# A change to a kernel

A Trainium2 kernel in raw Bass. Each change is traced through the code before it is run; then its result is given, and at the end why.

## The inputs

The reference program's inputs, by name, type and shape:

~~~text
L0_attn_hidden: float32 [4, 1024, 128]
L0_attn_Wk: float32 [32, 128]
L0_attn_Wv: float32 [32, 128]
L0_attn_Wq: float32 [32, 128]
L0_attn_Wo: float32 [128, 32]
L0_attn_ckw: float32 [32, 4]
L0_attn_ckb: float32 [32]
L0_attn_cvw: float32 [32, 4]
L0_attn_cvb: float32 [32]
L0_attn_cqw: float32 [32, 4]
L0_attn_cqb: float32 [32]
L0_attn_mW1: float32 [32, 32]
L0_attn_mW2: float32 [32, 32]
L0_attn_aW: float32 [32, 128]
L0_attn_ab: float32 [32]
L0_attn_eW: float32 [32, 128]
L0_attn_eb: float32 [32]
L0_attn_tW: float32 [32, 128]
L0_attn_tb: float32 [32]
L0_attn_norm_g: float32 [128]
L0_attn_gW: float32 [128, 128]
L0_attn_gb: float32 [128]
L0_ffn_Wqkv: float32 [6, 128, 3072]
L0_ffn_q_scale: float32 [6, 64]
L0_ffn_k_scale: float32 [6, 64]
L0_ffn_Wo: float32 [6, 1024, 128]
L0_ffn_ln_g: float32 [6, 128]
L0_ffn_ln_b: float32 [6, 128]
L0_ffn_W1: float32 [6, 128, 682]
L0_ffn_b1: float32 [6, 682]
L0_ffn_W2: float32 [6, 341, 128]
L0_ffn_b2: float32 [6, 128]
~~~

## The kernel

This version passes the check below. Parts that the changes do not touch are left out, as marked.

~~~python
from contextlib import ExitStack
import numpy as np
import concourse.bass as bass
from concourse import mybir
ALU = mybir.AluOpType
ACT = mybir.ActivationFunctionType
AX = mybir.AxisListType
F32 = mybir.dt.float32
BF16 = mybir.dt.bfloat16
P = 128
LN_EXP = "natural_log_exp_and_others"
SIGMOID = "sigmoid_and_others"
GELU = "gelu_and_others"
def transformer(nc, x_mid, Wqkv, q_scale, k_scale, Wo, ln_g, ln_b, W1, b1, W2, b2,
                rotary, masks, ident_in, center_in, out, DEPTH=6):
    DIM = Wqkv.shape[1]
    INNER = Wo.shape[1]
    DH = q_scale.shape[1]
    HEADS = INNER // DH
    PAIRS = HEADS // 2
    HALF = DH // 2
    B = 4
    WIN = P // B
    NW = x_mid.shape[1] // DIM
    S = NW * WIN
    HC = W2.shape[2] // DIM
    LAYERS = DEPTH
    TILES = LAYERS * NW
# ... lines 29 to 31 left out
    with ExitStack() as ctx:
        def sb(name, shape, dt=F32):
            return ctx.enter_context(nc.sbuf_tensor(name, shape, dt))
        def sem(name):
            return nc.alloc_semaphore(name)
        XS = sb("XS", [P, B, S + 1])
# ... lines 38 to 40 left out
        wo = sb("wo", [P, 2, PAIRS * DIM])
# ... lines 42 to 46 left out
        ident = sb("ident", [P, P])
# ... lines 48 to 50 left out
        maskb = sb("maskb", [P, 3 * PAIRS * 2 * WIN], BF16)
        R0 = ctx.enter_context(nc.psum_tensor("R0", [P, 1024], F32))
        R2 = ctx.enter_context(nc.psum_tensor("R2", [P, 1024], F32))
        R4 = ctx.enter_context(nc.psum_tensor("R4", [P, 1024], F32))
# ... lines 55 to 66 left out
def prep(nc, e):
    (XS, MS, w1, b1c, b2c, qks, ident, ones, identb, maskb, R0, R2, b6) = (e[k] for k in (
        "XS", "MS", "w1", "b1c", "b2c", "qks", "ident", "ones", "identb", "maskb", "R0", "R2", "b6"))
    DIM, DH, HALF, NW, HC, LAYERS, PAIRS, WIN, B = (e[k] for k in ("DIM", "DH", "HALF", "NW", "HC", "LAYERS", "PAIRS", "WIN", "B"))
# ... lines 71 to 73 left out
    with ExitStack() as ctx:
        def sb(name, shape, dt=F32):
            return ctx.enter_context(nc.sbuf_tensor(name, shape, dt))
# ... lines 77 to 89 left out
        banks = [R0[:, 0:512], R0[:, 512:1024], R2[:, 0:512], R2[:, 512:1024]]
        @block.tensor
        def _(pe):
            pe.wait_ge(s_in, 16 * 7)
            for g in range(GROUPS):
# ... lines 95 to 97 left out
                for j in range(G):
                    w = G * g + j
                    mm = pe.transpose(banks[g % 4][:, j * P:(j + 1) * P], X[:, w * DIM:(w + 1) * DIM], ident[:, :])
# ... lines 101 to 110 left out
        def _(act):
            for g in range(GROUPS):
                act.wait_ge(t_mm, g + 1)
                dst = XS[64:128, :, g * G * WIN + 1:(g + 1) * G * WIN + 1].rearrange("p b (w i) -> p w b i", w=G)
                act.activation(dst, spread(banks[g % 4], slice(64, 128), g), ACT.Copy).then_inc(t_up, 1)
# ... lines 116 to 123 left out
        def _(dve):
            dve.memset(XS[64:128, :, 0:1], 0.0)
            dve.memset(MS[64:128, :, 0:1], 0.0)
            for g in range(GROUPS):
                dve.wait_ge(t_mm, g + 1)
                dst = XS[0:64, :, g * G * WIN:(g + 1) * G * WIN].rearrange("p b (w i) -> p w b i", w=G)
                dve.tensor_copy(dst, spread(banks[g % 4], slice(0, 64), g)).then_inc(t_lo, 1)
            dve.wait_ge(s_in, 16 * 7)
            dve.tensor_copy(identb[:, :], ident[:, :])
            dve.tensor_copy(maskb[:, :].rearrange("p (m c k) -> p m c k", m=3, c=PAIRS),
                            maskf[:, :, :].unsqueeze(2).to_broadcast([P, 3, PAIRS, 2 * WIN]))
# ... lines 135 to 139 left out
def loads(nc, e, d):
    tab, wqkv, wo, w1, w2, b2c, qks, ident, center = (e[k] for k in (
        "tab", "wqkv", "wo", "w1", "w2", "b2c", "qks", "ident", "center"))
    DIM, DH, HALF, LAYERS = (e[k] for k in ("DIM", "DH", "HALF", "LAYERS"))
    X, lng, lnb, b1r, maskf, x_in, s_in, w1_in, m_in = (d[k] for k in (
        "X", "lng", "lnb", "b1r", "maskf", "x_in", "s_in", "w1_in", "m_in"))
    with ExitStack() as ctx:
        block = ctx.enter_context(nc.Block())
        @block.sync
        def _(sp):
            sp.dma_start(X[:, :], e["x_mid"]).then_inc(x_in, 16)
            sp.dma_start(ident[:, :], e["ident_in"]).then_inc(s_in, 16)
# ... lines 152 to 172 left out
def layer_norm(nc, e, X, resid, tag):
    DIM, NW = e["DIM"], e["NW"]
# ... lines 175 to 177 left out
    with ExitStack() as ctx:
        def sb(name, shape, dt=F32):
            return ctx.enter_context(nc.sbuf_tensor(name, shape, dt))
# ... lines 181 to 263 left out
        if resid is None and e["x_ready"] is not None:
            @block.gpsimd
            def _(pool):
                pool.wait_ge(done, GROUPS)
                pool.sem_inc(e["x_ready"], NW)
def finish(nc, e):
    XS, ident, R0, R2 = (e[k] for k in ("XS", "ident", "R0", "R2"))
    DIM, NW, WIN = (e[k] for k in ("DIM", "NW", "WIN"))
    G = 4
    GROUPS = NW // G
    with ExitStack() as ctx:
        X = ctx.enter_context(nc.sbuf_tensor("X", [P, NW * DIM], F32))
        x_tile = ctx.enter_context(nc.sbuf_tensor("x_tile", [P, 2, P], F32))
        gathered = nc.alloc_semaphore("f_gathered")
        t_mm = nc.alloc_semaphore("f_mm")
        t_ev = nc.alloc_semaphore("f_ev")
        banks = [R0[:, 0:512], R0[:, 512:1024], R2[:, 0:512], R2[:, 512:1024]]
        with nc.Block() as block:
            @block.vector
            def _(dve):
                for w in range(NW):
                    if w >= 2:
                        dve.wait_ge(t_mm, w - 1)
                    xv = x_tile[:, w % 2, :].rearrange("p (b i) -> p b i", i=WIN)
                    dve.tensor_copy(xv[0:64], lower(XS, w)).then_inc(gathered, 1)
                    dve.tensor_copy(xv[64:128], upper(XS, w)).then_inc(gathered, 1)
            @block.tensor
            def _(pe):
                for w in range(NW):
                    g, j = w // G, w % G
                    if j == 0 and g >= 4:
                        pe.wait_ge(t_ev, g - 3)
                    pe.wait_ge(gathered, 2 * w + 2)
                    pe.transpose(banks[g % 4][:, j * P:(j + 1) * P], x_tile[:, w % 2, :], ident[:, :]).then_inc(t_mm, 1)
            @block.scalar
            def _(act):
                for g in range(GROUPS):
                    act.wait_ge(t_mm, G * (g + 1))
                    act.activation(X[:, g * G * DIM:(g + 1) * G * DIM], banks[g % 4][:, :], ACT.Copy).then_inc(t_ev, 1)
        layer_norm(nc, dict(DIM=DIM, NW=NW, out=e["out"], x_ready=None), X, e["x_mid"], "last")
def stream(nc, e):
    (XS, MS, tab, wqkv, wo, w1, w2, b1c, b2c, qks, ident, center, ones, identb, maskb, R0, R2, R4, b6, b7) = (e[k] for k in (
        "XS", "MS", "tab", "wqkv", "wo", "w1", "w2", "b1c", "b2c", "qks", "ident", "center", "ones", "identb", "maskb",
        "R0", "R2", "R4", "b6", "b7"))
    DIM, DH, HALF, NW, HC, LAYERS, PAIRS, WIN, HEADS, INNER, TILES, B = (e[k] for k in (
        "DIM", "DH", "HALF", "NW", "HC", "LAYERS", "PAIRS", "WIN", "HEADS", "INNER", "TILES", "B"))
    QKS, SHIFT = e["QKS"], e["LOG2_SHIFT"]
    wqkv_in, wo_in = e["wqkv_in"], e["wo_in"]
    K2 = 2 * WIN
    HS = PAIRS * K2
    PEEL = 6
    with ExitStack() as ctx:
        def sb(name, shape, dt=F32):
            return ctx.enter_context(nc.sbuf_tensor(name, shape, dt))
        x_tile = sb("xt", [P, 2, P])
        q_squares = sb("q_squares", [P, INNER])
        k_squares = sb("k_squares", [P, INNER])
        q_sums = sb("q_sums", [P, HEADS, 2])
        k_sums = sb("k_sums", [P, HEADS, 2])
        q_clamped = sb("q_clamped", [P, HEADS])
        k_clamped = sb("k_clamped", [P, HEADS])
        q_log = sb("q_log", [P, HEADS])
        k_log = sb("k_log", [P, HEADS])
        q_rnorm = sb("q_rnorm", [P, HEADS])
        k_rnorm = sb("k_rnorm", [P, HEADS])
        normed_q = sb("normed_q", [P, INNER])
        normed_k = sb("normed_k", [P, INNER])
        rotated_q = sb("rotated_q", [P, INNER])
        rotated_k = sb("rotated_k", [P, INNER])
        scaled_tables = sb("scaled_tables", [P, 4 * DH])
        queries_t = sb("queries_t", [P, PAIRS, P])
        keys_t = sb("keys_t", [P, 2, PAIRS, P])
        row_max = sb("row_max", [P, 2, PAIRS])
        probs = sb("probs", [P, PAIRS, 2, K2])
        prob_sum = sb("prob_sum", [P, HEADS])
        inv_prob_sum = sb("inv_prob_sum", [P, HEADS])
        probs_t = sb("probs_t", [P, PAIRS, P])
        values_raw = sb("values_raw", [P, 2, 2, PAIRS * DH])
        values_ring = sb("values_ring", [P, B, PAIRS * DH])
        attn_out = sb("attn_out", [P, INNER])
        attn_out_t = sb("attn_out_t", [P, PAIRS, P])
        centred_squares = sb("centred_squares", [P, P])
        log_var = sb("log_var", [P, P])
        rstd = sb("rstd", [P, P])
        normed_mid = sb("normed_mid", [P, P])
        gate_gelu = sb("gate_gelu", [P, HC, P])
        activated = sb("activated", [P, HC, P])
        eps = sb("eps", [P, 1])
        norm_shift = sb("norm_shift", [P, 1])
        names = ("buffers_cleared keys_cleared weights_ready x_copied x_ready queries_made keys_made values_made "
                 "q_squared k_squared q_summed k_summed q_sums_clamped k_sums_clamped q_logged k_logged "
# ... lines 355 to 361 stand in the diff
        block = ctx.enter_context(nc.Block())
# ... lines 363 to 370 stand in the diff
            for l in range(LAYERS):
                for n in range(l * NW, l * NW + PEEL):
                    body(n, n % 2)
                with eng.Fori(l * NW + PEEL, (l + 1) * NW - 1, 2) as n:
                    body(n, 0, l)
                    body(n + 1, 1, l)
            for n in range(TILES, TILES + PEEL):
                body(n, n % 2)
        def layer(t, l):
            return t // NW if l is None else l
        def window(t, l):
            return t % NW if l is None else t - l * NW
        def here(t, l):
            return l is not None or 0 <= t < TILES
        def wait(eng, name, t, l):
            if l is not None or t >= 0:
                eng.wait_ge(s[name], t + 1)
        @block.tensor
        def _(pe):
            def project(n, par, l, part, region, sig):
                for h in range(2):
                    o = part * INNER + 512 * h
                    mm = pe.matmul(region[:, 512 * h:512 * h + 512], x_tile[:, par, :], wqkv[:, layer(n, l) % 2, o:o + 512],
# ... lines 394 to 401 stand in the diff
                    if l is None and n % NW == 0:
                        pe.wait_ge(s["weights_ready"], n // NW + 1)
                    wait(pe, "x_copied", n, l)
                    wait(pe, "attn_normed", n - 3, l)
                    if not here(n - 3, l):
                        wait(pe, "q_normed", n - 1, l)
                    project(n, par, l, 0, R4, "queries_made")
                if here(n - 3, l):
                    wait(pe, "attn_normed", n - 3, l)
                    if here(n - 1, l):
                        wait(pe, "values_in_sbuf", n - 1, l)
                    else:
                        wait(pe, "attn_in_sbuf", n - 4, l)
                    transposes(R2, attn_out, "attn_transposed")
                if here(n - 5, l):
                    wait(pe, "activations_made", n - 5, l)
                    for c in range(HC):
                        mm = pe.matmul(b7[:, 384:512], w2[:, layer(n - 5, l), c * DIM:(c + 1) * DIM], activated[:, c, :],
                                       start=(c == 0), stop=(c == HC - 1))
                    mm.then_inc(s["ffn_projected"], 1)
                if here(n - 1, l):
                    wait(pe, "q_rotated", n - 1, l)
                    wait(pe, "variance_logged", n - 4, l)
                    if not here(n - 4, l):
                        wait(pe, "maxima_subtracted", n - 2, l)
                    transposes(R0, rotated_q, "q_transposed")
                if here(n, l):
                    wait(pe, "attn_in_sbuf", n - 3, l)
                    if not here(n - 3, l):
                        wait(pe, "values_in_sbuf", n - 1, l)
                    project(n, par, l, 1, R2, "keys_made")
                if here(n - 3, l):
                    wait(pe, "attn_in_sbuf", n - 3, l)
                    wait(pe, "mid_normed", n - 4, l)
                    for p in range(PAIRS):
                        mm = pe.matmul(b6[:, 0:P], wo[:, layer(n - 3, l) % 2, p * DIM:(p + 1) * DIM], attn_out_t[:, p, :],
                                       start=(p == 0), stop=(p == PAIRS - 1))
                    mm.then_inc(s["attn_projected"], 1)
                if here(n - 1, l):
                    wait(pe, "k_rotated", n - 1, l)
                    wait(pe, "q_in_sbuf", n - 1, l)
                    transposes(R0, rotated_k, "k_transposed")
                if here(n - 4, l):
                    wait(pe, "mid_normed", n - 4, l)
                    wait(pe, "x_ready", n - 5, l)
                    for c in range(HC):
                        mm = pe.matmul(b7[:, c * P:(c + 1) * P], w1[:, layer(n - 4, l), (HC + c) * P:(HC + c + 1) * P], normed_mid[:, :],
                                       start=True, stop=True)
                    mm.then_inc(s["gate_made"], 1)
                if here(n - 2, l):
                    wait(pe, "exps_made", n - 2, l)
                    if here(n, l):
                        wait(pe, "q_normed", n, l)
                    else:
                        wait(pe, "attn_normed", n - 3, l)
                    transposes(R4, probs[:, :, :, :].rearrange("p c a k -> p (c a k)"), "probs_transposed")
                if here(n - 1, l):
                    wait(pe, "k_in_sbuf", n - 1, l)
                    if l is None and (n - 1) % NW == 0:
                        pe.wait_ge(s["keys_cleared"], (n - 1) // NW + 1)
                    m = 2 - par if l is not None or (n - 1) % NW else 0
                    for a in range(2):
                        pe.matmul(R0[:, a * HS:(a + 1) * HS], identb[:, :], maskb[:, m * HS:(m + 1) * HS],
                                  start=True, stop=False, skip_group_check=True)
                    for p in range(PAIRS):
                        for a in range(2):
                            q = slice(64 * a, 64 * a + 64)
                            for b in range(B):
                                t = slice(b * WIN, (b + 1) * WIN)
                                mm = pe.matmul(R0[t, a * HS + p * K2:a * HS + (p + 1) * K2], queries_t[q, p, t], keys_t[q, :, p, t],
                                               start=False, stop=True, skip_group_check=True)
                    mm.then_inc(s["scores_made"], 1)
                if here(n - 2, l):
                    wait(pe, "probs_in_sbuf", n - 2, l)
                    pe.wait_ge(s["values_by_key"], (n - 1) * (16 * 2 * B))
                    pe.sem_inc(s["attn_issued"], 1)
                    for p in range(PAIRS):
                        for a in range(2):
                            q = slice(64 * a, 64 * a + 64)
                            o = a * (INNER // 2) + p * DH
                            for b in range(B):
                                t = slice(b * WIN, (b + 1) * WIN)
                                mm = pe.matmul(R4[t, o:o + DH], probs_t[q, p, t], values_ring[q, b, p * DH:(p + 1) * DH],
                                               start=True, stop=True)
                    mm.then_inc(s["attn_made"], 1)
                if here(n - 3, l):
                    wait(pe, "mid_added", n - 3, l)
                    pe.matmul(b6[:, P:2 * P], center[:, :], MS[:, :, bass.ds(window(n - 3, l) * WIN, WIN)],
                              start=True, stop=True).then_inc(s["mid_centred"], 1)
                if here(n, l):
                    wait(pe, "k_normed", n, l)
                    project(n, par, l, 2, R2, "values_made")
                if here(n - 4, l):
                    wait(pe, "gelu_made", n - 4, l)
                    for c in range(HC):
                        mm = pe.matmul(b7[:, c * P:(c + 1) * P], w1[:, layer(n - 4, l), c * P:(c + 1) * P], normed_mid[:, :],
                                       start=True, stop=True)
                    mm.then_inc(s["hidden_made"], 1)
                if here(n - 3, l):
                    wait(pe, "mid_squared", n - 3, l)
                    if here(n - 1, l):
                        wait(pe, "maxima_subtracted", n - 1, l)
                    else:
                        wait(pe, "variance_logged", n - 4, l)
                    pe.matmul(R0[:, 0:P], ones[:, :], centred_squares[:, :], start=True, stop=True).then_inc(s["variance_made"], 1)
            pe.wait_ge(s["buffers_cleared"], 6)
            drive(pe, body)
        @block.scalar
        def _(act):
            def rnorm(t, l, clamped, clamp_sig, log, log_sig, dst, free_sig, sig):
                wait(act, clamp_sig, t, l)
                act.activation(log[:, :], clamped[:, :], ACT.Ln, scale=float(2 ** SHIFT)).then_inc(s[log_sig], 1)
                wait(act, log_sig, t, l)
                wait(act, free_sig, t - 1, l)
                act.activation(dst[:, :], log[:, :], ACT.Exp, bias=norm_shift[:, 0:1], scale=-0.5).then_inc(s[sig], 1)
            def body(n, par, l=None):
                if here(n, l):
                    wait(act, "queries_made", n, l)
                    wait(act, "q_summed", n - 1, l)
                    act.activation(q_squares[:, :], R4[:, :], ACT.Square).then_inc(s["q_squared"], 1)
# ... lines 522 to 528 stand in the diff
                    wait(act, "k_summed", n - 1, l)
                    act.activation(k_squares[:, :], R2[:, :], ACT.Square).then_inc(s["k_squared"], 1)
# ... lines 531 to 543 stand in the diff
                    wait(act, "activations_made", n - 5, l)
                    for c in range(HC):
                        ins = act.activation(gate_gelu[:, c, :], b7[:, c * P:(c + 1) * P], ACT.Gelu,
                                             bias=b1c[:, layer(n - 4, l), HC + c:HC + c + 1])
                    ins.then_inc(s["gelu_made"], 1)
                    act.preload_act_table_set(LN_EXP)
                if here(n - 3, l):
                    wait(act, "mid_centred", n - 3, l)
                    wait(act, "variance_made", n - 4, l)
                    act.activation(centred_squares[:, :], b6[:, P:2 * P], ACT.Square).then_inc(s["mid_squared"], 1)
                if here(n - 1, l):
                    wait(act, "maxima_subtracted", n - 1, l)
                    pr = probs[:, :, :, :].rearrange("p c a k -> p (c a k)")
                    act.activation(pr, pr, ACT.Exp, scale=QKS).then_inc(s["exps_made"], 1)
                if here(n, l):
                    wait(act, "values_made", n, l)
                    if l is not None or n > 1:
                        act.wait_ge(s["values_by_key"], (n - 1) * (16 * 2 * B))
                    act.activation(values_raw[:, par, :, :].rearrange("p a (c d) -> p c a d", d=DH),
                                   R2[:, :].rearrange("p (c a d) -> p c a d", a=2, d=DH), ACT.Copy).then_inc(s["values_in_sbuf"], 1)
                if here(n - 3, l):
                    wait(act, "variance_made", n - 3, l)
                    act.activation(log_var[:, :], R0[:, 0:P], ACT.Ln, bias=eps[:, 0:1], scale=1.0 / DIM).then_inc(s["variance_logged"], 1)
                    wait(act, "variance_logged", n - 3, l)
                    wait(act, "mid_normed", n - 4, l)
                    act.activation(rstd[:, :], log_var[:, :], ACT.Exp, scale=-0.5).then_inc(s["rstd_ready"], 1)
# ... lines 570 to 576 stand in the diff
        @block.vector
        def _(dve):
            dve.memset(keys_t[:, :, :, :], 0.0).then_inc(s["buffers_cleared"], 1)
            dve.memset(values_ring[:, :, :], 0.0).then_inc(s["buffers_cleared"], 1)
            dve.memset(q_sums[:, :, 1:2], 1e-24).then_inc(s["buffers_cleared"], 1)
            dve.memset(k_sums[:, :, 1:2], 1e-24).then_inc(s["buffers_cleared"], 1)
            dve.memset(eps[:, :], 1e-5).then_inc(s["buffers_cleared"], 1)
            dve.memset(norm_shift[:, :], 0.5 * SHIFT * float(np.log(2.0))).then_inc(s["buffers_cleared"], 1)
            dve.wait_ge(s["buffers_cleared"], 6)
            dve.sem_inc(s["keys_cleared"], 1)
            def square_sums(t, l, squares, sq_sig, sums, sum_sig, clamped, log_sig, sig):
                wait(dve, sq_sig, t, l)
                dve.tensor_reduce(sums[:, :, 0], heads(squares[:, :]), AX.X, ALU.add).then_inc(s[sum_sig], 1)
                wait(dve, sum_sig, t, l)
                wait(dve, log_sig, t - 1, l)
                dve.tensor_reduce(clamped[:, :], sums[:, :, :], AX.X, ALU.max).then_inc(s[sig], 1)
            def normed(t, l, region, rnorm, rn_sig, dst, free_sig, sig):
                wait(dve, rn_sig, t, l)
                wait(dve, free_sig, t - 1, l)
                dve.tensor_tensor(heads(dst[:, :]), heads(region[:, :]), rnorm[:, :].unsqueeze(2).to_broadcast([P, HEADS, DH]),
                                  ALU.mult).then_inc(s[sig], 1)
            def body(n, par, l=None):
                if here(n, l):
                    square_sums(n, l, q_squares, "q_squared", q_sums, "q_summed", q_clamped, "q_logged", "q_sums_clamped")
                    normed(n, l, R4, q_rnorm, "q_rnorm_ready", normed_q, "q_rotated", "q_normed")
                    square_sums(n, l, k_squares, "k_squared", k_sums, "k_summed", k_clamped, "k_logged", "k_sums_clamped")
                if here(n - 3, l):
                    w = window(n - 3, l)
                    wait(dve, "attn_projected", n - 3, l)
                    dve.tensor_tensor(lower(MS, w), tokens(b6[0:64, 0:P]), lower(XS, w), ALU.add)
                    dve.tensor_tensor(upper(MS, w), tokens(b6[64:128, 0:P]), upper(XS, w), ALU.add).then_inc(s["mid_added"], 1)
                if here(n, l):
                    normed(n, l, R2, k_rnorm, "k_rnorm_ready", normed_k, "k_rotated", "k_normed")
                if here(n - 1, l):
                    sv = R0[:, :].rearrange("p (a c k) -> p a c k", a=2, k=K2)
                    wait(dve, "scores_made", n - 1, l)
                    dve.tensor_reduce(row_max[:, :, :], sv, AX.X, ALU.max).then_inc(s["row_maxima"], 1)
                    if l is None and n % NW == 0 and n < TILES:
                        dve.memset(keys_t[:, 1, :, :], 0.0).then_inc(s["keys_cleared"], 1)
                    wait(dve, "row_maxima", n - 1, l)
                    wait(dve, "probs_transposed", n - 2, l)
                    dve.tensor_tensor(probs[:, :, :, :].rearrange("p c a k -> p a c k"), sv,
                                      row_max[:, :, :].unsqueeze(3).to_broadcast([P, 2, PAIRS, K2]), ALU.subtract).then_inc(s["maxima_subtracted"], 1)
                if here(n - 2, l):
                    wait(dve, "attn_made", n - 2, l)
                    wait(dve, "sums_inverted", n - 2, l)
                    wait(dve, "attn_transposed", n - 3, l)
                    dve.tensor_tensor(attn_out[:, :].rearrange("p (c a d) -> p c a d", a=2, d=DH),
                                      R4[:, :].rearrange("p (a c d) -> p c a d", a=2, d=DH),
                                      inv_prob_sum[:, :].rearrange("p (c a) -> p c a", a=2).unsqueeze(3).to_broadcast([P, PAIRS, 2, DH]),
                                      ALU.mult).then_inc(s["attn_normed"], 1)
                if here(n - 1, l):
                    wait(dve, "exps_made", n - 1, l)
                    dve.tensor_reduce(prob_sum[:, :], probs[:, :, :, :].rearrange("p c a k -> p (c a) k"), AX.X, ALU.add).then_inc(s["exp_sums"], 1)
                if here(n - 4, l):
                    wait(dve, "hidden_made", n - 4, l)
                    wait(dve, "gelu_made", n - 4, l)
                    wait(dve, "ffn_projected", n - 5, l)
                    for c in range(HC):
                        ins = dve.scalar_tensor_tensor(out=activated[:, c, :], in0=b7[:, c * P:(c + 1) * P],
                                                       scalar=b1c[:, layer(n - 4, l), c:c + 1], in1=gate_gelu[:, c, :],
                                                       op0=ALU.add, op1=ALU.mult)
                    ins.then_inc(s["activations_made"], 1)
                if here(n - 3, l):
                    wait(dve, "rstd_ready", n - 3, l)
                    wait(dve, "hidden_made", n - 4, l)
                    dve.tensor_tensor(normed_mid[:, :], b6[:, P:2 * P], rstd[:, :], ALU.mult).then_inc(s["mid_normed"], 1)
                if here(n - 4, l):
                    t = n - 4
                    w, b2 = window(t, l), b2c[:, layer(t, l):layer(t, l) + 1]
                    wait(dve, "ffn_projected", t, l)
                    if here(t + 1, l):
                        wait(dve, "x_copied", t + 1, l)
                    dve.scalar_tensor_tensor(out=lower(XS, w), in0=tokens(b7[0:64, 384:512]), scalar=b2[0:64], in1=lower(MS, w),
                                             op0=ALU.add, op1=ALU.add)
                    dve.scalar_tensor_tensor(out=upper(XS, w), in0=tokens(b7[64:128, 384:512]), scalar=b2[64:128], in1=upper(MS, w),
                                             op0=ALU.add, op1=ALU.add).then_inc(s["x_ready"], 1)
                if here(n - 1, l):
                    wait(dve, "exp_sums", n - 1, l)
                    dve.reciprocal(inv_prob_sum[:, :], prob_sum[:, :]).then_inc(s["sums_inverted"], 1)
# ... lines 657 to 690 left out
        def _(sp):
            def values(t, par, l=None):
                sp.wait_ge(s["values_in_sbuf"], t + 1)
                if l is not None or t > 0:
                    sp.wait_ge(s["attn_made"], t)
                for a in range(2):
                    for b in range(B):
                        q = 64 * a + WIN * par
                        sp.dma_start(values_ring[q:q + WIN, b, :], values_raw[b * WIN:(b + 1) * WIN, par, a, :]).then_inc(s["values_by_key"], 16)
# ... lines 700 to 702 left out
            sp.sem_inc(s["weights_ready"], 1)
            for l in range(LAYERS):
# ... lines 705 to 707 left out
                if l + 1 < LAYERS:
# ... lines 709 to 712 left out
                    if l >= 1:
                        sp.wait_ge(s["attn_projected"], t0)
# ... lines 715 to 719 left out
                if l + 1 < LAYERS:
                    sp.wait_ge(wqkv_in, 16 * (l + 2))
                    sp.wait_ge(wo_in, 16 * (l + 2))
                    sp.sem_inc(s["weights_ready"], 1)
                values(t0 + NW - 2, 0)
                values(t0 + NW - 1, 1)
            sp.wait_ge(s["values_by_key"], TILES * 16 * 2 * B)
def memory(nc, hidden, proj, cols, mW1T, mW2T, mW2, WoT, gWT, norm_g, gb, mean_in, ident_in, x_mid):
    B, WIN = 4, P // 4
    DIM = gWT.shape[0]
    D = mW1T.shape[0]
    NW = hidden.shape[1] // DIM
# ... lines 732 to 734 left out
    with ExitStack() as ctx:
        def sb(name, shape, dt=F32):
            return ctx.enter_context(nc.sbuf_tensor(name, shape, dt))
        Y = sb("Y", [P, NW * DIM])
        hT = sb("hT", [P, NW, P])
        big = sb("big", [P, 9, S])
        ident = sb("m_ident", [P, P])
        MT = sb("MT", [C, B, S])
        E = sb("E", [C, B, S])
        banks = [ctx.enter_context(nc.psum_tensor(f"bank{i}", [P, 512], F32)) for i in range(8)]
# ... lines 745 to 752 left out
def load_and_norm(nc, e):
    with ExitStack() as ctx:
# ... lines 755 to 757 left out
        def _(sp):
            sp.dma_start(e["Y"][:, :], e["hidden"]).then_inc(x_in, 16)
            sp.dma_start(e["ident"][:, :], e["ident_in"]).then_inc(x_in, 16)
# ... lines 761 to 763 left out
def gates(nc, e):
    Y, hT, big, ident, MT, E, banks = (e[k] for k in ("Y", "hT", "big", "ident", "MT", "E", "banks"))
    B, WIN, DIM, D, NW, S, C, NC = (e[k] for k in ("B", "WIN", "DIM", "D", "NW", "S", "C", "NC"))
    H2 = S // 512
    with ExitStack() as ctx:
        def sb(name, shape, dt=F32):
            return ctx.enter_context(nc.sbuf_tensor(name, shape, dt))
# ... lines 771 to 799 left out
        def _(pool):
# ... lines 801 to 806 left out
            pool.tensor_copy(MT[:, :, :].rearrange("p b (c t) -> p (b c) t", t=C),
                             ident[0:C, 0:C].unsqueeze(1).to_broadcast([C, B * NC, C])).then_inc(s["pad"], 1)
# ... lines 809 to 811 left out
        def _(pe):
            for g in range(NW // 4):
                if g >= 2:
                    pe.wait_ge(s["t_ev"], g - 1)
                for j in range(4):
                    w = 4 * g + j
                    mm = pe.transpose(banks[g % 2][:, j * P:(j + 1) * P], Y[:, w * DIM:(w + 1) * DIM], ident[:, :])
# ... lines 819 to 822 left out
            for i in ORDER:
                for h in range(H2):
                    if n >= 3:
                        pe.wait_ge(s["p_ev"], n - 2)
                    for b in range(B):
                        mm = pe.matmul(banks[2 + n % 3][b * D:(b + 1) * D, :], pw[:, i, :],
# ... lines 829 to 833 left out
            for i in range(3):
                pe.wait_ge(s["p_ev"], 2 * H2) if i < 2 else pe.wait_ge(s["sp"], H2)
                for h in range(H2):
                    if n >= 3:
                        pe.wait_ge(s["m_ev"], n - 2)
                    pe.matmul(banks[5 + n % 3][:, :], mean[:, :], sg[:, i, 512 * h:512 * h + 512],
                              start=True, stop=True).then_inc(s["m_mm"], 1)
                    n += 1
            for i in range(2):
                for b in range(B):
                    for h in range(H2):
                        pe.wait_ge(s["m_ev"], n - 2)
                        pe.matmul(banks[5 + n % 3][0:C, :], sel[:, b, :], sg[:, i, 512 * h:512 * h + 512],
# ... lines 847 to 849 left out
        def _(act):
# ... lines 851 to 853 left out
            for i in ORDER:
                if i == 5:
                    act.preload_act_table_set(LN_EXP)
                for h in range(H2):
                    src = banks[2 + n % 3][:, :]
                    hs = slice(512 * h, 512 * h + 512)
                    act.wait_ge(s["p_mm"], n + 1)
                    if i in (3, 4):
                        act.activation(sg[:, i - 3, hs], src, ACT.Sigmoid, bias=cl[:, 12 + i:13 + i]).then_inc(s["p_ev"], 1)
                    elif i == 5:
                        act.activation(sg[:, 2, hs], src, ACT.Identity, bias=cl[:, 17:18]).then_inc(s["p_ev"], 1)
# ... lines 865 to 874 left out
                    else:
                        act.activation(cin[:, i, PAD + 512 * h:PAD + 512 * h + 512], src, ACT.Copy).then_inc(s["p_ev"], 1)
# ... lines 877 to 879 left out
            for i in range(3):
                for h in range(H2):
                    act.wait_ge(s["m_mm"], n + 1)
                    act.activation(gm[:, i, 512 * h:512 * h + 512], banks[5 + n % 3][:, :], ACT.Identity,
                                   bias=offset[:, i:i + 1], scale=factor[i]).then_inc(s["m_ev"], 1)
                    n += 1
            for i, dst in ((0, aM), (1, eM)):
                for b in range(B):
                    for h in range(H2):
                        act.wait_ge(s["m_mm"], n + 1)
                        act.activation(dst[:, b, 512 * h:512 * h + 512], banks[5 + n % 3][0:C, :], ACT.Identity,
# ... lines 891 to 893 left out
        def _(dve):
# ... lines 895 to 899 left out
            for g in range(NW // 4):
                dve.wait_ge(s["t_mm"], g + 1)
                dve.tensor_copy(hT[:, 4 * g:4 * (g + 1), :].rearrange("p w n -> p (w n)"), banks[g % 2][:, :]).then_inc(s["t_ev"], 1)
            for h in range(H2):
                hs = slice(512 * h, 512 * h + 512)
# ... lines 905 to 936 left out
def chunks(nc, ctx0, e):
    big, ident, MT, E, banks = (e[k] for k in ("big", "ident", "MT", "E", "banks"))
    B, WIN, DIM, D, NW, S, C, NC = (e[k] for k in ("B", "WIN", "DIM", "D", "NW", "S", "C", "NC"))
    RT = ctx0.enter_context(nc.sbuf_tensor("RT", [D, NW, P], F32))
    BD = B * D
    with ExitStack() as ctx:
        def sb(name, shape, dt=F32):
            return ctx.enter_context(nc.sbuf_tensor(name, shape, dt))
# ... lines 945 to 958 left out
        error = sb("error", [C, BD])
# ... lines 960 to 990 left out
        pN, pZ, pR, pT, pQ0, pQ1, pU0, pU1 = banks
# ... lines 992 to 1063 left out
        def _(pe):
# ... lines 1065 to 1067 left out
            def nat_t(n, loop):
# ... lines 1069 to 1071 left out
                pe.sem_inc(s["small_products_issued"], 1)
                for i in range(5):
                    out = pN[0:C, i * P:(i + 1) * P] if i < 4 else pZ[0:C, 384:512]
                    mm = pe.transpose(out, staged[:, i, :], ident[:, :])
                mm.then_inc(s["tokens_transposed"], 1)
            def body(c, par, loop=False):
# ... lines 1078 to 1100 left out
                if here(c, loop):
# ... lines 1102 to 1104 left out
                    for b in range(B):
                        mm = pe.transpose(pT[0:D, b * C:(b + 1) * C], hidden[:, par, b * D:(b + 1) * D], ident[0:C, 0:C])
# ... lines 1107 to 1114 left out
                if here(c, loop):
# ... lines 1116 to 1118 left out
                    for b in range(B):
                        mm = pe.transpose(pT[0:D, B * C + b * C:B * C + (b + 1) * C], error[:, b * D:(b + 1) * D], ident[0:C, 0:C])
# ... lines 1121 to 1133 left out
                if here(R, loop):
# ... lines 1135 to 1138 left out
                    pe.sem_inc(s["small_products_issued"], 1)
                    for i in range(3):
                        for b in range(B):
                            bank = (pQ0, pQ1)[i // 2]
                            o = (i % 2) * B * C + b * C
                            mm = pe.transpose(bank[0:D, o:o + C], hidden_q[:, i, b * D:(b + 1) * D], ident[0:C, 0:C])
# ... lines 1145 to 1154 left out
                if here(c, loop):
# ... lines 1156 to 1159 left out
                    for b in range(B):
                        d = slice(b * D, (b + 1) * D)
# ... lines 1162 to 1181 left out
        def _(act):
            for m, src in ((0, e["mW1T"]), (1, e["mW2T"]), (2, e["mW2"])):
                for b in range(B):
                    act.dma_start(state[:, 0, m, b, 0, :], src).then_inc(s["state_loaded"], 16)
            act.preload_act_table_set(LN_EXP)
            def body(c, par, loop=False):
# ... lines 1188 to 1196 left out
                if here(c, loop):
                    wait(act, "hidden_transposed", c)
                    wait(act, "hidden_by_queries", c - 2, loop)
                    act.activation(hidden_t[:, par, :, :].rearrange("p b t -> p (b t)"), pT[0:D, 0:B * C], ACT.Copy).then_inc(s["hidden_t_in_sbuf"], 1)
                    wait(act, "error_transposed", c)
                    wait(act, "dhidden_made", c - 1, loop)
                    act.activation(error_t[:, :, :].rearrange("p b t -> p (b t)"), pT[0:D, B * C:2 * B * C], ACT.Copy).then_inc(s["error_t_in_sbuf"], 1)
# ... lines 1204 to 1209 left out
                if here(R, loop):
# ... lines 1211 to 1213 left out
                    act.activation(hf[:, 0:512], pQ0[0:D, :], ACT.Copy).then_inc(s["query_hidden_t_in_sbuf"], 1)
                    act.activation(hf[:, 512:768], pQ1[0:D, 0:256], ACT.Copy).then_inc(s["query_hidden_t_in_sbuf"], 1)
                if here(n, loop):
# ... lines 1217 to 1221 left out
                    act.activation(by_token[:, 1 - par, 0:4, :].rearrange("p i d -> p (i d)"), pN[0:C, :], ACT.Copy)
                    act.activation(by_token[:, 1 - par, 4, :], pZ[0:C, 384:512], ACT.Copy).then_inc(s["tokens_in_sbuf"], 1)
                if here(R, loop):
                    wait(act, "read_made", R)
                    act.activation(RT[:, bass.ds(R * (C // WIN), C // WIN), :].rearrange("p w (b i) -> p w b i", b=B),
                                   pQ1[0:D, B * C:2 * B * C].rearrange("p (b w i) -> p w b i", b=B, i=WIN), ACT.Copy).then_inc(s["read_in_sbuf"], 1)
# ... lines 1228 to 1356 left out
def output(nc, e):
    Y, hT, banks, RT = e["Y"], e["hT"], e["banks"], e["RT"]
    B, WIN, DIM, D, NW, S = (e[k] for k in ("B", "WIN", "DIM", "D", "NW", "S"))
# ... lines 1360 to 1362 left out
    with ExitStack() as ctx:
        def sb(name, shape, dt=F32):
            return ctx.enter_context(nc.sbuf_tensor(name, shape, dt))
# ... lines 1366 to 1375 left out
        on = sb("on", [P, 2, N])
# ... lines 1377 to 1389 left out
        def _(pe):
            pe.wait_ge(s["w_in"], 64)
            for g in range(GROUPS):
                if g >= 2:
                    pe.wait_ge(s["on"], g - 1)
                for j in range(G):
                    w = G * g + j
                    mm = pe.matmul(banks[g % 2][:, j * DIM:(j + 1) * DIM], RT[:, w, :], woT[:, :], start=True, stop=True)
# ... lines 1398 to 1400 left out
                for j in range(G):
                    w = G * g + j
                    mm = pe.matmul(banks[2 + g % 2][:, j * DIM:(j + 1) * DIM], hT[:, w, :], gwT[:, :], start=True, stop=True)
                mm.then_inc(s["g_mm"], 1)
        @block.scalar
        def _(act):
            act.preload_act_table_set(LN_EXP)
            act.wait_ge(s["ep"], 1)
            for g in range(GROUPS):
# ... lines 1410 to 1412 left out
                act.activation(osq[:, g % 2, :], banks[g % 2][:, :], ACT.Square).then_inc(s["sq"], 1)
# ... lines 1414 to 1418 left out
        def _(dve):
            dve.memset(ep[:, :], 1e-6).then_inc(s["ep"], 1)
            dve.wait_ge(s["w_in"], 64)
            for g in range(GROUPS):
# ... lines 1423 to 1428 left out
                dve.tensor_tensor(w3(ga[:, r, :]), w3(banks[2 + r][:, :]), bc(gbb), ALU.add).then_inc(s["ga"], 1)
# ... lines 1430 to 1432 left out
                dve.tensor_tensor(w3(on[:, r, :]), w3(banks[r][:, :]), rm[:, g, :].unsqueeze(2).to_broadcast([P, G, DIM]),
# ... lines 1434 to 1509 left out
~~~

## The check

Each version is built for the chip and then run in the instruction-level simulator with its race detector on. The run must end, and the outputs must be finite and agree with the reference within bounds. A version can fail by a data race, a semaphore race, a deadlock, NaN or inf, wrong values, a read of memory that it has not written, or a refusal by the build. The simulator fills memory that was never written with NaN and refuses most reads of bytes that still belong to an earlier tile.

## Change 1, to the kernel above

~~~diff
--- before.py
+++ after.py
@@ -355,7 +355,7 @@
                  "q_rnorm_ready k_rnorm_ready q_normed k_normed tables_scaled q_sin k_sin q_cos k_cos "
                  "q_rotated k_rotated q_transposed k_transposed q_in_sbuf k_in_sbuf scores_made row_maxima "
                  "maxima_subtracted exps_made exp_sums sums_inverted probs_transposed probs_in_sbuf "
-                 "values_in_sbuf values_by_key attn_issued attn_made attn_normed attn_transposed attn_in_sbuf attn_projected "
+                 "values_in_sbuf values_by_key transposes_issued attn_issued attn_made attn_normed attn_transposed attn_in_sbuf attn_projected "
                  "mid_added mid_centred mid_squared variance_made variance_logged rstd_ready mid_normed "
                  "gate_made gelu_made hidden_made activations_made ffn_projected").split()
         s = {n: nc.alloc_semaphore("s_" + n) for n in names}
@@ -363,8 +363,9 @@
         Q4 = lambda t: t.rearrange("p (h s d) -> p h s d", s=2, d=HALF)
         swapped = lambda t: Q4(t)[:, :, ::-1, :]
         heads = lambda t: t.rearrange("p (h d) -> p h d", d=DH)
-        flat = lambda t: t.rearrange("p c k -> p (c k)")
         tokens = lambda t: t.rearrange("p (b i) -> p b i", i=WIN)
+        halves = lambda t: t.rearrange("p c (r k) -> p r c k", r=2)
+        banks = lambda t: t.rearrange("p (r c k) -> p r c k", r=2, c=PAIRS)
         def table(i):
             return scaled_tables[:, i * DH:(i + 1) * DH].rearrange("p (s d) -> p s d", s=2).unsqueeze(1).to_broadcast([P, HEADS, 2, HALF])
         def drive(eng, body):
@@ -394,8 +395,12 @@
                                    start=True, stop=True)
                 mm.then_inc(s[sig], 1)
             def transposes(region, src, sig):
+                pe.sem_inc(s["transposes_issued"], 1)
                 for p in range(PAIRS):
-                    mm = pe.transpose(region[:, p * P:(p + 1) * P], src[:, p * P:(p + 1) * P], ident[:, :])
+                    for r in range(2):
+                        t = slice(64 * r, 64 * r + 64)
+                        o = 512 * r + 64 * p
+                        mm = pe.transpose(region[:, o:o + 64], src[t, p * P:(p + 1) * P], ident[t, t])
                 mm.then_inc(s[sig], 1)
             def body(n, par, l=None):
                 if here(n, l):
@@ -522,7 +527,7 @@
                 if here(n - 1, l):
                     wait(act, "q_transposed", n - 1, l)
                     wait(act, "scores_made", n - 2, l)
-                    act.activation(flat(queries_t[:, :, :]), R0[:, :], ACT.Copy).then_inc(s["q_in_sbuf"], 1)
+                    act.activation(halves(queries_t[:, :, :]), banks(R0[:, :]), ACT.Copy).then_inc(s["q_in_sbuf"], 1)
                 if here(n, l):
                     rnorm(n, l, q_clamped, "q_sums_clamped", q_log, "q_logged", q_rnorm, "q_normed", "q_rnorm_ready")
                     wait(act, "keys_made", n, l)
@@ -531,13 +536,13 @@
                 if here(n - 1, l):
                     wait(act, "k_transposed", n - 1, l)
                     wait(act, "scores_made", n - 2, l)
-                    act.activation(flat(keys_t[:, 1 - par, :, :]), R0[:, :], ACT.Copy).then_inc(s["k_in_sbuf"], 1)
+                    act.activation(halves(keys_t[:, 1 - par, :, :]), banks(R0[:, :]), ACT.Copy).then_inc(s["k_in_sbuf"], 1)
                 if here(n, l):
                     rnorm(n, l, k_clamped, "k_sums_clamped", k_log, "k_logged", k_rnorm, "k_normed", "k_rnorm_ready")
                 if here(n - 2, l):
                     wait(act, "probs_transposed", n - 2, l)
                     wait(act, "attn_made", n - 3, l)
-                    act.activation(flat(probs_t[:, :, :]), R4[:, :], ACT.Copy).then_inc(s["probs_in_sbuf"], 1)
+                    act.activation(halves(probs_t[:, :, :]), banks(R4[:, :]), ACT.Copy).then_inc(s["probs_in_sbuf"], 1)
                 if here(n - 4, l):
                     act.preload_act_table_set(GELU)
                     wait(act, "gate_made", n - 4, l)
@@ -570,7 +575,7 @@
                 if here(n - 2, l):
                     wait(act, "attn_transposed", n - 2, l)
                     wait(act, "attn_projected", n - 3, l)
-                    act.activation(flat(attn_out_t[:, :, :]), R2[:, :], ACT.Copy).then_inc(s["attn_in_sbuf"], 1)
+                    act.activation(halves(attn_out_t[:, :, :]), banks(R2[:, :]), ACT.Copy).then_inc(s["attn_in_sbuf"], 1)
             act.preload_act_table_set(LN_EXP)
             act.wait_ge(s["buffers_cleared"], 6)
             drive(act, body)
~~~

### Trace

1. Hunks in order.
- The name list gains `transposes_issued`, one more semaphore.
- The lambda `flat` goes; `halves` ("p c (r k) -> p r c k") and `banks` ("p (r c k) -> p r c k", c=PAIRS) arrive.
- `transposes` gains a `sem_inc`. Each 128-row transpose becomes two 64-row ones, for r=0,1, writing `region[:, o:o+64]` with o = 512r+64p. It touches R2, R0 (twice) and R4.
- Four Scalar copies change view: R0 to `queries_t`, R0 to `keys_t[:, 1 - par]`, R4 to `probs_t`, R2 to `attn_out_t`.

2. Sizes. `R0` is [P, 1024], and the old code wrote `region[:, p*P:(p+1)*P]` and copied all of `R0[:, :]` into [P, PAIRS, P], so PAIRS=8. With two heads per pair and INNER=1024, DH=64. WIN=32, K2=64, HS=512.

3. Does the new output stay in bounds and cover everything? p=0: o=0 and 512. p=3: 192 and 704. p=7: 448 and 960, the latter ending at 1024. The r=0 writes tile 0..511 and the r=1 writes tile 512..1023, with no gap or overlap. No output crosses a 2 KiB bank (512 fp32).

4. Are the values right? `src[t, p*P:(p+1)*P]` is [64, 128] and `ident[t, t]` is the 64x64 diagonal block, an identity for r=0 and for r=1. The output is [128, 64] with out[f, k] = src[64r+k, p*128+f]. So region[f, 512r+64p+k] holds token 64r+k. `banks(R0)` indexes 512r+64c+k. `halves(queries_t)` at (r, c, k) is element c*128+64r+k, that is `queries_t[f, c, 64r+k]`. Both views are [128, 2, 8, 64]. The consumer `queries_t[q, p, t]` therefore sees the same token order as before.

5. Same for the other three. `keys_t[:, 1 - par, :, :]` has rank 3 after its integer index, so `halves` fits. `probs_t` is read as `probs_t[q, p, t]`, where q selects 64a..64a+63 on partitions (half a and key) and t selects query tokens on the free axis. The source is the flattened (c a k), so columns p*128.. are (a, k) of pair p. `attn_out_t[:, p, :]` is again [feature, token]. All four producers go through the one helper, and all four printed readers of those regions were converted. No mismatched pair remains.

6. Is each operand legal? Both inputs of the r=1 transpose start at partition 64, a permitted row position; output starts at partition 0 with 128 rows. The scores already use K=64 at base 64 through `queries_t[q, p, t]`. Everything is fp32, so the Trainium skill's pairwise warning for 1- and 2-byte transposes does not bite. The Scalar views have a partition dim plus three free dims (steps 64, 128, 1 on the output; 512, 64, 1 on the input), the same rank as the `values_raw` copy. Later dims stay inside the partition row.

7. Row tiles and banks. The Trainium skill (PSUM page) states that two TensorE writes from different row tiles of one tiling mode into one bank and quadrant collide. Here r=0 uses rows 0-63 and always bank 0 of the region; r=1 uses rows 64-127 and always bank 1. Pair p=0: R0 bank 0, then bank 1; p=1: bank 0 from rows 0-63 again. Never do rows 64-127 write bank 0. This is precisely why the layout puts 512r first.

8. Neighbours on TensorE. The question is whether a K=64 product elsewhere meets these in a bank from the other rows. Scores write `R0[t, a*HS + ...]`: rows 64a, bank a. Attention writes `R4[t, a*512 + ...]`: rows 64a, bank a. Both follow the same assignment. In the tail at n=TILES+1, the R4 transposes are followed by the attention products into R4, with rows matching banks and a wait on `probs_in_sbuf` between. The remaining neighbours (`project`, the w1/w2/wo products, mask, center, ones) use all 128 rows, so they overlap either tile in the array and do not run beside it.

9. Do the waits still hold for every half? Previously the first transpose needed all rows. Now rows 64-127 are independent of rows 0-63, so the r=1 weights might be fetched ahead of the wait if that wait sat only on the r=0 instruction. The added `pe.sem_inc(s["transposes_issued"], 1)` stands after the waits and before both tiles, as `attn_issued` does before the attention products. In-order sequencing makes it pass the waits first, so neither tile is dispatched before them. For example, at n=10 the q transposes follow `q_rotated` >= 10, then the sem_inc, then 16 transposes.

10. Does `mm.then_inc` on the last one cover all? The last is p=7, r=1. The Trainium skill's TensorE page states that concurrent matmuls complete in program order and that one increment on the last is sound. So `q_transposed` covers both banks' writes and both halves' reads of `rotated_q`.

11. Do both banks become free before the first write? Bank 1 is now written at the second instruction rather than the fifth. All the waits precede the helper and cover whole regions: R0 for q by `variance_logged` n-4 (variance itself followed `maxima_subtracted` n-2), R0 for k by `q_in_sbuf`, R4 by `q_normed` n (plus the earlier `queries_made` square feeding it), R2 by `values_in_sbuf` n-1. No reader depended on the half order.

12. Written-bits. Each score group starts with mask products `start=True` over the full 512 columns of each bank, so bits left by the transposes are cleared and reset on all columns. Variance, attention and projections start with `start=True`.

13. The new semaphore. Only TensorE increments it, nothing waits on it, and it grows by four per tile, less than `values_by_key` by far (256 per tile). The name list goes from 59 to 60; the total over the left-out parts cannot be formed, but the growth is one.

14. Names. `banks` does not clash with a printed name in `stream`; `PAIRS` is bound there. Every printed use of `flat` in `stream` was converted. Lines 657 to 690 are left out, so a use there cannot be ruled out by sight.

15. Weighing: layout, banks, waits and operand rules all close. The riskiest new access is the r=1 transpose writing bank 1 beside the r=0 one, with its operand fetch independent of the first tile. It is closed by `o = 512 * r + 64 * p` and by the `sem_inc` after the waits. The forecast is a pass, with residual doubt over semaphore count and unseen lines.

Verdict before the run: it passes the check (chance of passing: 88 in 100).

### Result

The version passed the check. It also gave the right result on a Trainium2 chip.

## Why change 1 passed

A near version failed with a data race:

~~~text
PsumBankConflict: PSUM bank conflict (core 0): PE WRITE(R0) and the earlier PE WRITE(R0) both use PSUM bank 1, partitions 0-31, and nothing orders them: the earlier instruction is PE instruction #1604 and engine PE is only synchronized with PE instructions through #1598. PSUM collision: two Tensor Engine matmuls from different row tiles (stationary operands at SBUF partitions 64 and 0, tiling mode 64x128) write the same PSUM bank quadrant (partitions 0-127 and 0-127) without ordering. The PE array runs different row tiles of one tiling mode concurrently; on trn2 this is NRT error 1004 (PSUM_COLLISION) at 4 or more fp32 columns per matmul and silently wrong sums at 1-2 columns.
[cut]
~~~

From that version to this one (the hunks that bear on the fault; one other is left out):

~~~diff
--- before.py
+++ after.py
@@ -364,6 +364,7 @@
         swapped = lambda t: Q4(t)[:, :, ::-1, :]
         heads = lambda t: t.rearrange("p (h d) -> p h d", d=DH)
-        flat = lambda t: t.rearrange("p c k -> p (c k)")
         tokens = lambda t: t.rearrange("p (b i) -> p b i", i=WIN)
+        halves = lambda t: t.rearrange("p c (r k) -> p r c k", r=2)
+        banks = lambda t: t.rearrange("p (r c k) -> p r c k", r=2, c=PAIRS)
         def table(i):
             return scaled_tables[:, i * DH:(i + 1) * DH].rearrange("p (s d) -> p s d", s=2).unsqueeze(1).to_broadcast([P, HEADS, 2, HALF])
@@ -395,9 +396,10 @@
                 mm.then_inc(s[sig], 1)
             def transposes(region, src, sig):
-                for i in range(2 * PAIRS):
-                    r = i % 2
-                    p = (i // 4) + (PAIRS // 2) * ((i // 2 + r) % 2)
-                    t = slice(64 * r, 64 * (r + 1))
-                    mm = pe.transpose(region[:, p * P + 64 * r:p * P + 64 * (r + 1)], src[t, p * P:(p + 1) * P], ident[t, t])
+                pe.sem_inc(s["transposes_issued"], 1)
+                for p in range(PAIRS):
+                    for r in range(2):
+                        t = slice(64 * r, 64 * r + 64)
+                        o = 512 * r + 64 * p
+                        mm = pe.transpose(region[:, o:o + 64], src[t, p * P:(p + 1) * P], ident[t, t])
                 mm.then_inc(s[sig], 1)
             def body(n, par, l=None):
@@ -526,5 +528,5 @@
                     wait(act, "q_transposed", n - 1, l)
                     wait(act, "scores_made", n - 2, l)
-                    act.activation(flat(queries_t[:, :, :]), R0[:, :], ACT.Copy).then_inc(s["q_in_sbuf"], 1)
+                    act.activation(halves(queries_t[:, :, :]), banks(R0[:, :]), ACT.Copy).then_inc(s["q_in_sbuf"], 1)
                 if here(n, l):
                     rnorm(n, l, q_clamped, "q_sums_clamped", q_log, "q_logged", q_rnorm, "q_normed", "q_rnorm_ready")
@@ -535,5 +537,5 @@
                     wait(act, "k_transposed", n - 1, l)
                     wait(act, "scores_made", n - 2, l)
-                    act.activation(flat(keys_t[:, 1 - par, :, :]), R0[:, :], ACT.Copy).then_inc(s["k_in_sbuf"], 1)
+                    act.activation(halves(keys_t[:, 1 - par, :, :]), banks(R0[:, :]), ACT.Copy).then_inc(s["k_in_sbuf"], 1)
                 if here(n, l):
                     rnorm(n, l, k_clamped, "k_sums_clamped", k_log, "k_logged", k_rnorm, "k_normed", "k_rnorm_ready")
@@ -541,5 +543,5 @@
                     wait(act, "probs_transposed", n - 2, l)
                     wait(act, "attn_made", n - 3, l)
-                    act.activation(flat(probs_t[:, :, :]), R4[:, :], ACT.Copy).then_inc(s["probs_in_sbuf"], 1)
+                    act.activation(halves(probs_t[:, :, :]), banks(R4[:, :]), ACT.Copy).then_inc(s["probs_in_sbuf"], 1)
                 if here(n - 4, l):
                     act.preload_act_table_set(GELU)
@@ -574,5 +576,5 @@
                     wait(act, "attn_transposed", n - 2, l)
                     wait(act, "attn_projected", n - 3, l)
-                    act.activation(flat(attn_out_t[:, :, :]), R2[:, :], ACT.Copy).then_inc(s["attn_in_sbuf"], 1)
+                    act.activation(halves(attn_out_t[:, :, :]), banks(R2[:, :]), ACT.Copy).then_inc(s["attn_in_sbuf"], 1)
             act.preload_act_table_set(LN_EXP)
             act.wait_ge(s["buffers_cleared"], 6)
~~~

The weak place is two 64-row transposes side by side. With `t = slice(64 * r, 64 * r + 64)` they occupy different row tiles, and the skill's PSUM page and the message both state the deciding rule: unordered writes from different row tiles of one tiling mode must not meet in one bank and quadrant. The line that keeps it is `o = 512 * r + 64 * p`: p runs 0 to 7, so r=0 writes columns 0 to 511 and r=1 writes 512 to 1023, one bank each. The views `halves` and `banks` in the four copies restore token order.

The near version used `p = (i // 4) + (PAIRS // 2) * ((i // 2 + r) % 2)`. By hand: i=0 gives r=0, p=0, first bank; i=1 gives r=1, p=4, columns 576 to 639, second bank; i=2 gives r=0, p=4, columns 512 to 575, second bank again. Rows 64 to 127 and rows 0 to 63 thus write the same bank back to back. The message reports this kind of pair: two PE writes to R0, bank 1, stationary operands at partitions 64 and 0, mode 64x128. It prints an instruction id only for the earlier write; i=1 with i=2 is the likely pair. The separate effect of `pe.sem_inc(s["transposes_issued"], 1)` is not run.

The trace in hindsight. The forecast was right. Step 7 decided it by tying row tile r to bank r; step 4 closed the layout. Step 13 is false in "256 per tile": `16 * 2 * B` with B=4 is 128 per tile. Its 59 to 60 names and four increments per tile recount correctly. Step 9 gives the likely purpose of the added `sem_inc`; no run of this layout without it is shown, so that part rests on reasoning. Steps 13 and 14 left open the semaphore total and a possible use of `flat` in the omitted lines; the successful build and run settle both. The chip run also supports step 6 on the operands.

To carry over. When a full-height transpose is split into row tiles of TensorE, list row tile and PSUM bank for each successive write, and check that unordered writes from different row tiles of one tiling mode never share a bank and quadrant; then check that every reader's view follows the new column order.
